# A change to a kernel

A Trainium2 kernel in raw Bass. Each change is traced through the code before it is run; then its result is given, and at the end why.

## The inputs

From the reference program:

~~~python
kernel_name = 'mk_decoder_postln_d1_seqx_r4_ea8e71'
~~~

The reference program's inputs, by name, type and shape:

~~~text
x: float32 [32, 256, 256]
ctx_1024: float32 [32, 256, 256]
mask_Bx1x1xS2_ik0: int32 [32, 1, 1, 256]
L0_attn_wq: float32 [256, 256]
L0_attn_wk: float32 [256, 256]
L0_attn_wv: float32 [256, 256]
L0_xattn_Wq: float32 [256, 256]
L0_xattn_bq: float32 [256]
L0_xattn_Wk: float32 [256, 256]
L0_xattn_bk: float32 [256]
L0_xattn_Wv: float32 [256, 256]
L0_xattn_bv: float32 [256]
L0_xattn_Wo: float32 [256, 256]
L0_xattn_bo: float32 [256]
L0_ffn_router_w: float32 [256, 8]
L0_ffn_router_b: float32 [8]
L0_ffn_w1: float32 [8, 256, 1024]
L0_ffn_b1: float32 [8, 1024]
L0_ffn_w2: float32 [8, 1024, 256]
L0_ffn_b2: float32 [8, 256]
~~~

## The kernel

This version passes the check below. Parts that the changes do not touch are left out, as marked.

~~~python
import functools
from contextlib import ExitStack
import numpy as np
import concourse.bass as bass
from concourse import mybir
F32 = mybir.dt.float32
BF16 = mybir.dt.bfloat16
U32 = mybir.dt.uint32
I32 = mybir.dt.int32
ALU = mybir.AluOpType
ACT = mybir.ActivationFunctionType
AX = mybir.AxisListType
P = 128
D = 256
H = 16
R = D // H
S = 256
T2 = S // P
# ... lines 19 to 22 left out
SCALE = 1.0 / 4.0
MASK_VALUE = -1.0e9 / SCALE
# ... lines 25 to 27 left out
DUOS = H // 2
S_BANKS, W_BANKS = 2, 4
SELF, CROSS = 0, 1
Q, K = 0, 1
E = 8
# ... lines 33 to 35 left out
TOKENS = 32 * S
CAP = -(-32 * S * 5 // (E * 4))
ROWS = E * CAP
# ... lines 39 to 42 left out
HALF = CHUNK // 2
# ... lines 44 to 52 left out
        self.sem, self.per = sem, per
    def count(self, b, k=None):
        return b * self.per + (self.per if k is None else k)
    def due(self, b, k=None):
        value = self.count(b, k)
        return not isinstance(value, int) or value > 0
# ... lines 59 to 77 left out
def attend(nc, first_weights, x_rows, x_cols, ctx_cols, mask_cols, w_self, w_cross, biases, tables, router, x2_out,
# ... lines 79 to 81 left out
    with ctx:
# ... lines 83 to 86 left out
        def both(name, per_self, per_cross=None):
            return [steps(name + "_self", per_self), steps(name + "_cross", per_cross or per_self)]
# ... lines 89 to 104 left out
        src = [sb("xT", [P, KD, S]), sb("ctxT", [P, KD, S])]
# ... lines 106 to 110 left out
        stack = [sb(f"stack{t}", [P, 2, GROUPS_OF_4, S]) for t in (SELF, CROSS)]
# ... lines 112 to 114 left out
        prob = sb("prob", [P, H, 2 * S])
        outT = [sb(f"outT{t}", [P, 4, S]) for t in (SELF, CROSS)]
# ... lines 117 to 119 left out
        stats = sb("stats", [P, T2, 6])
# ... lines 121 to 126 left out
        x1T = sb("x1T", [P, KD, S])
        att2 = sb("att2", [P, T2, D])
        attT = sb("attT", [P, KD, S])
# ... lines 130 to 132 left out
        x2T = sb("x2T", [P, KD, S])
        fill = sb("fill", [P, SPARE, ROW])
        send = sb("send", [P, 2, TOP, T2, ROW])
        lg = sb("lg", [P, T2, E])
        best = sb("best", [P, T2, E])
        which = sb("which", [P, T2, E], U32)
        below = sb("below", [P, T2, E])
        grown = sb("grown", [P, T2, E])
# ... lines 141 to 143 left out
        pick = sb("pick", [P, TOP, T2, E])
        chosen = sb("chosen", [P, T2, E], BF16)
        base = sb("base", [P, TOP, T2])
        carry = sb("carry", [P, E])
        pos = sb("pos", [P, T2, E])
        at_pos = sb("at_pos", [P, TOP, T2, E])
# ... lines 150 to 154 left out
        expert = sb("expert", [P, E])
        count_i = sb("count_i", [P, SPARE], I32)
        token_i = sb("token_i", [P, T2], I32)
        expert_i = sb("expert_i", [P, E], I32)
# ... lines 159 to 162 left out
        ps_s = ctx.enter_context(nc.psum_tensor("ps_s", [P, S_BANKS, T2, S], F32))
        ps_e = ctx.enter_context(nc.psum_tensor("ps_e", [P, 2, T2, S], F32))
        ps_w = ctx.enter_context(nc.psum_tensor("ps_w", [P, W_BANKS, 512], F32))
        load_first = steps("load_first", 4 * 16)
        load_w = steps("load_w", 12 * 16)
        src_in = both("src_in", 16)
        res_in = steps("res_in", 16)
        max_in = both("max_in", 2 * 4 * 16)
        x2_sent = steps("x2_sent", 16)
        consts = steps("consts", 2)
        filled = steps("filled", 7)
        masks = steps("masks", 4)
        zeroed = steps("zeroed", 2)
        tables_made = steps("tables_made", 6)
        top = steps("top", 5)
        grew = steps("grew", 1)
        shared = steps("shared", 2)
        chose = steps("chose", 4)
        count_mm = steps("count_mm", 1)
        count_ev = steps("count_ev", 2)
        slotted = steps("slotted", 8)
        owned = steps("owned", 1)
        rows_sent = steps("rows_sent", TOP)
        gone = steps("gone", 16 * TOP * T2)
        slots_zero = ctx.enter_context(nc.semaphore("slots_zero"))
        spin_made = ctx.enter_context(nc.semaphore("spin_made"))
        v_mm = both("v_mm", 1)
        v_ev = both("v_ev", 1)
        qk_mm = both("qk_mm", 2)
        qk_ev = both("qk_ev", 6, 2)
        pad = both("pad", 2, 5)
        tr_mm = both("tr_mm", 4)
        tr_ev = both("tr_ev", 4)
        s_mm = both("s_mm", DUOS)
        s_max = both("s_max", H)
        neg_mm = both("neg_mm", 2)
        neg_ev = both("neg_ev", 2)
        e_mm = both("e_mm", DUOS)
        e_exp = both("e_exp", H)
        pv_mm = both("pv_mm", 2)
        pv_ev = both("pv_ev", 2)
        o_mm = both("o_mm", 2)
        ln = both("ln", 12, 11)
        ln_r = both("ln_r", 2)
        col_mm = both("col_mm", 1)
        col_ev = both("col_ev", 1)
        proj_mm = steps("proj_mm", 1)
        x1b_made = steps("x1b_made", 1)
        x2T_mm = steps("x2T_mm", 1)
        x2T_ev = steps("x2T_ev", 1)
        r_mm = steps("r_mm", 1)
        r_ev = steps("r_ev", 1)
        fences = {e: ctx.enter_context(nc.semaphore("fence_" + e)) for e in ("pool", "dve")}
        def slots_of(emit, eng):
            def step(i):
                emit(i, SELF, CROSS, i, i - 2)
                emit(i, CROSS, SELF, i - 1, i)
            for i in range(NB + 3):
                step(i)
        def there(b):
            return not isinstance(b, int) or 0 <= b < NB
        def score_tile(X, bX, Y, bY, m):
            return ps_e if m % 2 == 1 and not there(bY) else ps_s
        def shift_tile(X, bX, Y, bY, m):
            return ps_s if m % 2 == 1 and not there(bX) else ps_e
        def before(T, b):
            other = b - 2 if T == SELF else b + 1
            return min(other, NB - 1) if isinstance(other, int) else other
        def by_head(a, t):
            return a[:, t, :].rearrange("p (m r) -> p m r", r=R)
        def max_columns(X, p):
            g, j = divmod(p, HG)
            return smax[X][:, :].rearrange("p (f j g t) -> p f j g t", f=2, j=HG, g=2)[:, g // 2, j:j + 2, g % 2, :]
# ... lines 236 to 241 left out
        for X, Y, oX, oY in ((SELF, CROSS, 0, -2), (CROSS, SELF, -1, 0)):
            a = at[X]
            for m in range(DUOS):
                if m == 0:
                    uses.append(("pv", X, 1, oX - 1))
                elif m == DUOS // 2:
# ... lines 248 to 278 left out
        def bank(name, T, k=0):
# ... lines 280 to 302 left out
        def _(sp):
# ... lines 304 to 327 left out
            def store_x2(b):
# ... lines 329 to 331 left out
                sp.dma_start(DRAMS.sums[bass.ds(b * S, S), :].rearrange("(t p) d -> p t d", p=P),
# ... lines 333 to 361 left out
            sp.wait_ge(slots_zero, (E + 1) * 16)
        @block.tensor
        def _(pe):
# ... lines 365 to 375 left out
            def take_bank(name, T, b, k=0):
                n = bank(name, T, k)
                if n in held:
                    steps_of, at_b, at_k = held[n]
                    pe.wait_ge(steps_of.sem, steps_of.count(at_b, at_k))
                held[n] = reader(name, T, b, k)
            def values(X, b, t):
# ... lines 383 to 388 left out
                for k in range(KD):
                    mm = nc.tensor.matmul(work("values", X)[:, t * D:(t + 1) * D], src[X][:, k, t * P:(t + 1) * P],
                                          wv[X][:, k, :], start=(k == 0), stop=(k == KD - 1))
                if t == T2 - 1:
                    mm.then_inc(v_mm[X].sem, 1)
            def project(Y, b, n):
                half, piece = divmod(n, 2)
# ... lines 396 to 399 left out
                out = work("project", Y, half)
                if Y == SELF:
                    mm = nc.tensor.matmul(out, src[SELF][:, piece, half * P:(half + 1) * P], wqk[SELF][:, piece, :],
                                          start=(piece == 0), stop=(piece == KD - 1))
                else:
                    part, left = ((K, src[CROSS]), (Q, x1T))[half]
                    if n == 2:
                        pe.wait_ge(col_ev[SELF].sem, col_ev[SELF].count(b))
                    for k in range(KD):
                        mm = nc.tensor.matmul(out[:, piece * D:(piece + 1) * D], left[:, k, piece * P:(piece + 1) * P],
                                              wqk[CROSS][:, k, part * D:(part + 1) * D],
                                              start=(k == 0), stop=(k == KD - 1))
                if piece == 1:
                    mm.then_inc(qk_mm[Y].sem, 1)
            def make_stack(name, Y, b, half):
                part = K if name == "stack_k" else Q
                if Y == CROSS and part == Q:
                    pe.wait_ge(qk_ev[CROSS].sem, qk_ev[CROSS].count(b))
                else:
                    pe.wait_ge(pad[Y].sem, pad[Y].count(b))
                take_bank(name, Y, b, half)
                for gg in range(2):
                    g = 2 * half + gg
                    for t in range(T2):
                        mm = nc.tensor.transpose(work(name, Y, half)[:, gg * S + t * P:gg * S + (t + 1) * P],
                                                 padded[Y][:, t, part, HG * g:HG * g + HG, :]
                                                 .rearrange("p h r -> p (h r)"), ident[:, :])
                mm.then_inc(tr_mm[Y].sem, 1)
            def strip(h, rows):
                return slice(STRIP * (h % HG), STRIP * (h % HG) + rows)
            tile_reader = {}
            def take_tile(tile, steps_of, b, m):
                if tile.name in tile_reader:
                    reads, at_b, at_k = tile_reader[tile.name]
                    pe.wait_ge(reads.sem, reads.count(at_b, at_k))
                tile_reader[tile.name] = (steps_of, b, 2 * m + 2)
            def duo(X, bX, Y, bY, m):
                if there(bX):
                    if m % 4 == 0:
                        pe.wait_ge(tr_ev[X].sem, tr_ev[X].count(bX, m // 2 + 2))
                    scores = score_tile(X, bX, Y, bY, m)
                    take_tile(scores, s_max[X], bX, m)
                if there(bY):
                    if m % 4 == 0:
                        pe.wait_ge(max_in[Y].sem, max_in[Y].count(bY, 64 + 16 * m))
                    shifted = shift_tile(X, bX, Y, bY, m)
                    take_tile(shifted, e_exp[Y], bY, m)
                for t in range(T2):
                    if there(bX):
                        for p in (2 * m, 2 * m + 1):
                            rows = strip(p, SCORE_ROWS)
                            mm = nc.tensor.matmul(scores[:, p % 2, t, :],
                                                  stack[X][rows, Q, p // HG, t * P:(t + 1) * P],
                                                  stack[X][rows, K, p // HG, :], start=True, stop=True)
                        if t == T2 - 1:
                            mm.then_inc(s_mm[X].sem, 1)
                    if there(bY):
                        for p in (2 * m, 2 * m + 1):
                            h = shifted_head(p)
                            rows = strip(h, SHIFT_ROWS)
                            mm = nc.tensor.matmul(shifted[:, p % 2, t, :],
                                                  stack[Y][rows, K, h // HG, t * P:(t + 1) * P],
                                                  stack[Y][rows, Q, h // HG, :], start=True, stop=True)
                        if t == T2 - 1:
                            mm.then_inc(e_mm[Y].sem, 1)
            def with_values(Y, b, half):
                pe.wait_ge(e_exp[Y].sem, e_exp[Y].count(b, H // 2 * (half + 1)))
                if half == 0:
                    pe.wait_ge(v_ev[Y].sem, v_ev[Y].count(b))
                take_bank("pv", Y, b, half)
                for gg in range(2):
                    for t in range(T2):
                        for j in range(HG):
                            h = HG * (2 * half + gg) + j
                            mm = nc.tensor.matmul(work("pv", Y, half)[32 * j:32 * j + 32, gg * S:(gg + 1) * S],
                                                  val[Y][:, t, h, :], prob[:, h, t * S:(t + 1) * S],
                                                  start=(t == 0), stop=(t == T2 - 1))
                mm.then_inc(pv_mm[Y].sem, 1)
            def out_rows(X, b, t):
                pe.wait_ge(pv_ev[X].sem, pv_ev[X].count(b))
                take_bank("out_rows", X, b, t)
                for g in range(4):
                    mm = nc.tensor.transpose(work("out_rows", X, t)[:, g * P:(g + 1) * P], outT[X][:, g, t * P:(t + 1) * P], ident[:, :])
                mm.then_inc(o_mm[X].sem, 1)
            def columns(X, b):
                pe.wait_ge(ln[X].sem, ln[X].count(b, 12 if X == SELF else 4))
                take_bank("columns", X, b)
                rows = x1 if X == SELF else att2
                for k in range(KD):
                    for t in range(T2):
                        mm = nc.tensor.transpose(work("columns", X)[:, k * S + t * P:k * S + (t + 1) * P],
                                                 rows[:, t, k * P:(k + 1) * P], ident[:, :])
                mm.then_inc(col_mm[X].sem, 1)
            def project_out(b):
                pe.wait_ge(col_ev[CROSS].sem, col_ev[CROSS].count(b))
                take_bank("project_out", CROSS, b)
                for t in range(T2):
                    for k in range(KD):
                        mm = nc.tensor.matmul(work("project_out", CROSS)[:, t * D:(t + 1) * D],
                                              attT[:, k, t * P:(t + 1) * P], wo[:, k, :],
                                              start=(k == 0), stop=(k == KD - 1))
                mm.then_inc(proj_mm.sem, 1)
            def x2_columns(b):
                pe.wait_ge(ln[CROSS].sem, ln[CROSS].count(b))
                take_bank("x2_columns", CROSS, b)
                for k in range(KD):
                    for t in range(T2):
                        mm = nc.tensor.transpose(work("x2_columns", CROSS)[:, k * S + t * P:k * S + (t + 1) * P],
                                                 x2[:, t, k * P:(k + 1) * P], ident[:, :])
                mm.then_inc(x2T_mm.sem, 1)
            def route(b):
                pe.wait_ge(x2T_ev.sem, x2T_ev.count(b))
                take_bank("route", CROSS, b)
                for t in range(T2):
                    for k in range(KD):
                        mm = nc.tensor.matmul(work("route", CROSS)[:, t * 8:(t + 1) * 8], x2T[:, k, t * P:(t + 1) * P],
                                              rw[:, k, :], start=(k == 0), stop=(k == KD - 1))
                mm.then_inc(r_mm.sem, 1)
            def count(b):
                if b == 0:
                    pe.wait_ge(tables_made.sem, tables_made.count(0))
                pe.wait_ge(chose.sem, chose.count(b, 3))
                take_bank("count", CROSS, b)
                out = work("count", CROSS)
                nc.tensor.matmul(out[:, 0:E], upto[:, :], chosen[:, 0, :], start=True, stop=True)
                nc.tensor.matmul(out[:, E:2 * E], upto[:, :], chosen[:, 1, :], start=True, stop=False)
                nc.tensor.matmul(out[:, E:2 * E], ones_b[:, :], chosen[:, 0, :], start=False, stop=True)
                nc.tensor.matmul(out[:, 2 * E:3 * E], ones_b[:, :], chosen[:, 0, :], start=True, stop=False)
                nc.tensor.matmul(out[:, 2 * E:3 * E], ones_b[:, :], chosen[:, 1, :], start=False, stop=True)\
                  .then_inc(count_mm.sem, 1)
            def max_rows(X, b, half):
                pe.wait_ge(s_max[X].sem, s_max[X].count(b, H // 2 * (half + 1)))
# ... lines 532 to 534 left out
            def emit(i, X, Y, bX, bY):
                a = at[X]
                for m in range(DUOS):
# ... lines 538 to 540 left out
                    elif m == DUOS // 2 and there(bY):
# ... lines 542 to 565 left out
                        make_stack("stack_k", Y, bY + 1, 0)
                    if there(bY + 1) and m == a["stack_q"]:
                        make_stack("stack_q", Y, bY + 1, 0)
                    if there(i - 3) and m == a.get("route"):
                        route(i - 3)
                    for t in range(T2):
                        if there(bX) and m == a["values"][t]:
                            values(X, bX, t)
                    if (i, X, m) in spins:
                        pe.wait_ge(s_max[CROSS].sem, s_max[CROSS].count(last))
                        pe.wait_ge(e_exp[CROSS].sem, e_exp[CROSS].count(last))
                        keep_warm(spins[i, X, m])
            for n in range(4):
                project(SELF, 0, n)
            pe.wait_ge(consts.sem, consts.count(0))
            make_stack("stack_k", SELF, 0, 0)
            make_stack("stack_q", SELF, 0, 0)
            slots_of(emit, pe)
        @block.scalar
        def _(act):
            def empty_rows(n):
                act.wait_ge(zeroed.sem, zeroed.count(0))
                if n < E:
                    act.dma_start(DRAMS.slots[n * SPARE * P:(n + 1) * SPARE * P, :]
                                  .rearrange("(k p) d -> p k d", p=P), fill[:, :, :]).then_inc(slots_zero, 16)
                else:
                    act.dma_start(DRAMS.sums[TOKENS:TOKENS + SPARE * P, :].rearrange("(k p) d -> p k d", p=P),
                                  fill[:, :, 0:D]).then_inc(slots_zero, 16)
            def stack_columns(name, Y, b, half):
                part = K if name == "stack_k" else Q
                act.wait_ge(tr_mm[Y].sem, tr_mm[Y].count(b, 2 * half + (1 if part == K else 2)))
                if part == K and e_mm[Y].due(b - 1, 4 * half + 4):
                    act.wait_ge(e_mm[Y].sem, e_mm[Y].count(b - 1, 4 * half + 4))
                nc.scalar.copy(stack[Y][:, part, 2 * half:2 * half + 2, :],
                               work(name, Y, half).rearrange("p (g s) -> p g s", g=2)).then_inc(tr_ev[Y].sem, 1)
            def exponentials(Y, b, m, shifted):
                act.wait_ge(e_mm[Y].sem, e_mm[Y].count(b, m + 1))
                if m % 4 == 0:
                    half = m // 4
                    if pv_mm[1 - Y].due(before(Y, b)):
                        act.wait_ge(pv_mm[1 - Y].sem, pv_mm[1 - Y].count(before(Y, b), half + 1))
                    if pv_mm[Y].due(b - 1):
                        act.wait_ge(pv_mm[Y].sem, pv_mm[Y].count(b - 1, half + 1))
                h = shifted_head(2 * m)
                nc.scalar.activation(prob[:, h:h + 2, :].rearrange("p h s -> p (h s)"),
                                     shifted[:, :, :, :].rearrange("p h t s -> p (h t s)"),
                                     ACT.Exp, scale=SCALE).then_inc(e_exp[Y].sem, 2)
            def out_columns(Y, b, half):
                act.wait_ge(pv_mm[Y].sem, pv_mm[Y].count(b, half + 1))
                if half == 0:
                    if o_mm[Y].due(b - 1):
                        act.wait_ge(o_mm[Y].sem, o_mm[Y].count(b - 1))
                nc.scalar.copy(outT[Y][:, 2 * half:2 * half + 2, :],
                               work("pv", Y, half).rearrange("p (g s) -> p g s", g=2)).then_inc(pv_ev[Y].sem, 1)
            def max_rows(X, b, half):
                act.wait_ge(neg_mm[X].sem, neg_mm[X].count(b, half + 1))
                if max_in[X].due(b - 1):
                    act.wait_ge(max_in[X].sem, max_in[X].count(b - 1))
                nc.scalar.copy(nrows[X][half][:, :], work("max_rows", X, half)[0:H, 0:P]).then_inc(neg_ev[X].sem, 1)
            def columns(X, b):
                act.wait_ge(col_mm[X].sem, col_mm[X].count(b))
                if X == SELF:
                    if qk_mm[CROSS].due(b - 1):
                        act.wait_ge(qk_mm[CROSS].sem, qk_mm[CROSS].count(b - 1))
                else:
                    if proj_mm.due(b - 1):
                        act.wait_ge(proj_mm.sem, proj_mm.count(b - 1))
                nc.scalar.copy((x1T if X == SELF else attT)[:, :, :],
                               work("columns", X).rearrange("p (k s) -> p k s", k=KD)).then_inc(col_ev[X].sem, 1)
            def x2_columns(b):
                act.wait_ge(x2T_mm.sem, x2T_mm.count(b))
                if r_mm.due(b - 1):
                    act.wait_ge(r_mm.sem, r_mm.count(b - 1))
                nc.scalar.copy(x2T[:, :, :], work("x2_columns", CROSS).rearrange("p (k s) -> p k s", k=KD)).then_inc(x2T_ev.sem, 1)
            def gates(b):
                act.wait_ge(top.sem, top.count(b))
                if chose.due(b - 1):
                    act.wait_ge(chose.sem, chose.count(b - 1))
                nc.scalar.activation(grown[:, :, :], below[:, :, :], ACT.Exp).then_inc(grew.sem, 1)
            def rows_to_send(b):
                act.wait_ge(ln[CROSS].sem, ln[CROSS].count(b))
                if gone.due(b - 2):
                    act.wait_ge(gone.sem, gone.count(b - 2))
                for c in range(TOP):
                    nc.scalar.copy(send[:, b % 2, c, :, 0:D], x2[:, :, :]).then_inc(rows_sent.sem, 1)
            def emit(i, X, Y, bX, bY):
                a = at[X]
                for m in range(DUOS):
                    n = (2 * i + X - 1) * DUOS + m
                    if 0 <= n <= E:
                        empty_rows(n)
                    if there(bY):
                        exponentials(Y, bY, m, shift_tile(X, bX, Y, bY, m))
                    if m == 0 and there(bX - 1):
                        out_columns(X, bX - 1, 1)
                    elif m == DUOS // 2 and there(bY):
                        out_columns(Y, bY, 0)
                    if there(bY) and m == MAX1:
                        max_rows(Y, bY, 1)
                    if there(bX) and m == STACK_K1:
                        stack_columns("stack_k", X, bX, 1)
                    if there(bX) and m == STACK_Q1:
                        stack_columns("stack_q", X, bX, 1)
                    if there(i - 3) and m == a.get("x2_columns"):
                        x2_columns(i - 3)
                    if there(bX - 1) and m == a["columns"]:
                        columns(X, bX - 1)
                    if there(bX) and m == MAX0:
                        max_rows(X, bX, 0)
                    if there(i - 3) and X == SELF and m == 5:
                        rows_to_send(i - 3)
                    if there(i - 3) and X == CROSS and m == 1:
                        gates(i - 3)
                    if there(bY + 1) and m == a["stack_k"]:
                        stack_columns("stack_k", Y, bY + 1, 0)
                    if there(bY + 1) and m == a["stack_q"]:
                        stack_columns("stack_q", Y, bY + 1, 0)
            stack_columns("stack_k", SELF, 0, 0)
            stack_columns("stack_q", SELF, 0, 0)
            slots_of(emit, act)
        @block.vector
        def _(dve):
            nc.vector.memset(spin[:, :], 1.0).then_inc(spin_made, 1)
            def masks_of_all():
                dve.wait_ge(load_w.sem, load_w.count(0))
                nc.vector.tensor_copy(mask_f[:, :], mask_i[:, :]).then_inc(masks.sem, 1)
                dve.wait_ge(masks.sem, masks.count(0, 1))
                nc.vector.tensor_scalar(hidden_f[:, :], mask_f[:, :], 0.0, None, ALU.is_equal).then_inc(masks.sem, 1)
                dve.wait_ge(masks.sem, masks.count(0, 2))
                by_tile = hidden_f[:, :].rearrange("p (b t) -> p b t", t=T2)
                nc.vector.tensor_scalar(mask_all[:, :, :, 0], by_tile, -1.0, 1.0, ALU.mult, ALU.add).then_inc(masks.sem, 1)
                nc.vector.tensor_scalar(mask_all[:, :, :, 1], by_tile, MASK_VALUE, None, ALU.mult).then_inc(masks.sem, 1)
            nc.vector.memset(padded[SELF][:, :, :, :, :], 0.0).then_inc(consts.sem, 1)
            dve.wait_ge(consts.sem, consts.count(0, 1))
            for t in range(T2):
                nc.vector.memset(padded[SELF][:, t, Q, :, MASK_ROW], 1.0)
                last = nc.vector.memset(padded[SELF][:, t, K, :, MAX_ROW], -1.0)
            last.then_inc(consts.sem, 1)
            dve.wait_ge(load_first.sem, load_first.count(0))
            def maxima(X, b, p, scores):
                dve.wait_ge(s_mm[X].sem, s_mm[X].count(b, p // 2 + 1))
                if p % (H // 2) == 0:
                    if neg_mm[X].due(b - 1, p // (H // 2) + 1):
                        dve.wait_ge(neg_mm[X].sem, neg_mm[X].count(b - 1, p // (H // 2) + 1))
                nc.vector.tensor_reduce(max_columns(X, p), scores[:, :, :, :], AX.X, ALU.max)\
                  .then_inc(s_max[X].sem, 2)
            def values(X, b):
                dve.wait_ge(v_mm[X].sem, v_mm[X].count(b))
                if pv_mm[X].due(b - 1):
                    dve.wait_ge(pv_mm[X].sem, pv_mm[X].count(b - 1))
                rows = work("values", X).rearrange("p (t h r) -> p t h r", t=T2, h=H)
                if X == SELF:
                    nc.vector.tensor_copy(val[X][:, :, :, 0:R], rows).then_inc(v_ev[X].sem, 1)
                else:
                    bias = bias_v[:, :].rearrange("p (h r) -> p h r", h=H).unsqueeze(1).to_broadcast([P, T2, H, R])
                    nc.vector.tensor_tensor(val[X][:, :, :, 0:R], rows, bias, ALU.add).then_inc(v_ev[X].sem, 1)
            def cross_part(b, half):
                part = (K, Q)[half]
                dve.wait_ge(qk_mm[CROSS].sem, qk_mm[CROSS].count(b, half + 1))
                rows = work("project", CROSS, half).rearrange("p (t h r) -> p t h r", t=T2, h=H)
                bias = bias_qk[:, part * D:(part + 1) * D].rearrange("p (h r) -> p h r", h=H).unsqueeze(1)\
                    .to_broadcast([P, T2, H, R])
                if part == K:
                    if pad[CROSS].due(b - 1):
                        dve.wait_ge(pad[CROSS].sem, pad[CROSS].count(b - 1))
                    out = keys[:, :, :].rearrange("p t (h r) -> p t h r", h=H)
                else:
                    if tr_mm[CROSS].due(b - 1):
                        dve.wait_ge(tr_mm[CROSS].sem, tr_mm[CROSS].count(b - 1))
                    out = padded[CROSS][:, :, Q, :, 0:R]
                nc.vector.tensor_tensor(out, rows, bias, ALU.add).then_inc(qk_ev[CROSS].sem, 1)
            def turn(b, t):
                dve.wait_ge(qk_mm[SELF].sem, qk_mm[SELF].count(b, t + 1))
                if pad[SELF].due(b - 1):
                    dve.wait_ge(pad[SELF].sem, pad[SELF].count(b - 1))
                pairs = work("project", SELF, t).rearrange("p (h c r) -> p h c r", c=2, r=R // 2)
                cos = rope_c[:, t, :].unsqueeze(1).to_broadcast([P, 2 * 2 * H, R // 2])
                sin = rope_s[:, t, :].unsqueeze(1).to_broadcast([P, 2 * H, R // 2])
# ... lines 744 to 749 left out
                nc.vector.tensor_tensor(turned[:, :, 1, :], pairs[:, :, 0, :], sin, ALU.mult).then_inc(qk_ev[SELF].sem, 1)
            def mean_and_variance(X, b, done, rows, st):
                s = ln[X]
                dve.wait_ge(s.sem, s.count(b, done))
                for t in range(T2):
                    nc.vector.bn_stats(st[:, t, :], rows[:, t, :]).then_inc(s.sem, 1)
                dve.wait_ge(s.sem, s.count(b, done + 2))
                dve.sem_inc(fences["dve"])
                for t in range(T2):
                    nc.vector.bn_aggr(mv[X][:, t, :], st[:, t, :]).then_inc(s.sem, 1)
            def normalise(X, b, rows, out):
                s = ln[X]
                dve.wait_ge(ln_r[X].sem, ln_r[X].count(b))
                for t in range(T2):
                    nc.vector.tensor_scalar(out[:, t, :], rows[:, t, :], mv[X][:, t, 0:1], rstd[X][:, t:t + 1],
                                            ALU.subtract, ALU.mult).then_inc(s.sem, 1)
            def divide(X, b, t):
                s, dst = ln[X], (att, att2)[X]
                dve.wait_ge(o_mm[X].sem, o_mm[X].count(b, t + 1))
                heads = work("out_rows", X, t).rearrange("p (h r) -> p h r", h=H)
                if t == 0:
                    if col_mm[X].due(b - 1):
                        dve.wait_ge(col_mm[X].sem, col_mm[X].count(b - 1))
                    if s.due(b - 1):
                        dve.wait_ge(s.sem, s.count(b - 1))
                    if ln[1 - X].due(before(X, b)):
                        dve.wait_ge(ln[1 - X].sem, ln[1 - X].count(before(X, b), 4))
                nc.vector.reciprocal(rden[:, t, :], heads[:, :, R]).then_inc(s.sem, 1)
                dve.wait_ge(s.sem, s.count(b, 2 * t + 1))
                nc.vector.tensor_tensor(dst[:, t, :].rearrange("p (h r) -> p h r", h=H), heads[:, :, 0:R],
                                        rden[:, t, :].unsqueeze(2).to_broadcast([P, H, R]), ALU.mult)\
                  .then_inc(s.sem, 1)
            def first_norm(b):
                dve.wait_ge(res_in.sem, res_in.count(b))
                dve.wait_ge(ln[SELF].sem, ln[SELF].count(b, 4))
                for t in range(T2):
                    nc.vector.tensor_tensor(y[:, t, :], att[:, t, :], x_res[:, t, :], ALU.add).then_inc(ln[SELF].sem, 1)
                mean_and_variance(SELF, b, 6, y, stats)
            def first_normed(b):
                if col_mm[SELF].due(b - 1):
                    dve.wait_ge(col_mm[SELF].sem, col_mm[SELF].count(b - 1))
                if x1b_made.due(b - 1):
                    dve.wait_ge(x1b_made.sem, x1b_made.count(b - 1))
                normalise(SELF, b, y, x1)
            def second_norm(b):
                dve.wait_ge(proj_mm.sem, proj_mm.count(b))
                dve.wait_ge(x1b_made.sem, x1b_made.count(b))
                nc.vector.tensor_tensor(y2[:, :, :].rearrange("p t d -> p (t d)"), work("project_out", CROSS),
                                        x1b[:, :, :].rearrange("p t d -> p (t d)"), ALU.add).then_inc(ln[CROSS].sem, 1)
                mean_and_variance(CROSS, b, 5, y2, stats2)
            def second_normed(b):
                if x2_sent.due(b - 1):
                    dve.wait_ge(x2_sent.sem, x2_sent.count(b - 1))
                if x2T_mm.due(b - 1):
                    dve.wait_ge(x2T_mm.sem, x2T_mm.count(b - 1))
                if rows_sent.due(b - 1):
                    dve.wait_ge(rows_sent.sem, rows_sent.count(b - 1))
                normalise(CROSS, b, y2, x2)
            def routing_logits(b):
                dve.wait_ge(r_mm.sem, r_mm.count(b))
                if chose.due(b - 1):
                    dve.wait_ge(chose.sem, chose.count(b - 1))
                nc.vector.tensor_tensor(lg[:, :, :], work("route", CROSS)[:, 0:T2 * E].rearrange("p (t e) -> p t e", e=E),
                                        rb[:, :].unsqueeze(1).to_broadcast([P, T2, E]), ALU.add).then_inc(r_ev.sem, 1)
                dve.wait_ge(r_ev.sem, r_ev.count(b))
                dve.sem_inc(fences["dve"])
                for t in range(T2):
                    nc.vector.max(best[:, t, :], lg[:, t, :]).then_inc(top.sem, 1)
                dve.wait_ge(top.sem, top.count(b, 2))
                dve.sem_inc(fences["dve"])
                for t in range(T2):
                    nc.vector.max_index(which[:, t, :], best[:, t, :], lg[:, t, :]).then_inc(top.sem, 1)
                nc.vector.tensor_tensor(below[:, :, :], best[:, :, :], best[:, :, 0:1].to_broadcast([P, T2, E]),
                                        ALU.subtract).then_inc(top.sem, 1)
            def shares(b):
# ... lines 825 to 827 left out
                nc.vector.tensor_reduce(total[:, :], grown[:, :, :], AX.X, ALU.add).then_inc(shared.sem, 1)
                dve.wait_ge(shared.sem, shared.count(b, 1))
                nc.vector.reciprocal(share[:, :], total[:, :]).then_inc(shared.sem, 1)
            def choose(b):
# ... lines 832 to 838 left out
                nc.vector.tensor_tensor(pick[:, :, :, :].rearrange("p c t e -> p t c e"),
                                        expert[:, :].unsqueeze(1).unsqueeze(1).to_broadcast([P, T2, TOP, E]),
                                        which[:, :, 0:TOP].unsqueeze(3).to_broadcast([P, T2, TOP, E]), ALU.is_equal)\
# ... lines 842 to 847 left out
                  .then_inc(chose.sem, 1)
                nc.vector.tensor_scalar(base[:, :, :], which[:, :, 0:TOP].rearrange("p t c -> p c t"), float(CAP), None,
                                        ALU.mult).then_inc(chose.sem, 1)
            def positions(b):
                dve.wait_ge(count_mm.sem, count_mm.count(b))
                if slotted.due(b - 1):
                    dve.wait_ge(slotted.sem, slotted.count(b - 1))
                    dve.wait_ge(count_ev.sem, count_ev.count(b - 1))
                ps = work("count", CROSS)
                nc.vector.scalar_tensor_tensor(pos[:, :, :], ps[:, 0:T2 * E].rearrange("p (t e) -> p t e", e=E), -1.0,
                                               carry[:, :].unsqueeze(1).to_broadcast([P, T2, E]), ALU.add, ALU.add)\
                  .then_inc(count_ev.sem, 1)
                dve.wait_ge(count_ev.sem, count_ev.count(b, 1))
                nc.vector.tensor_tensor(carry[:, :], carry[:, :], ps[:, T2 * E:(T2 + 1) * E], ALU.add)\
                  .then_inc(count_ev.sem, 1)
            def own_positions(b):
                dve.wait_ge(slotted.sem, slotted.count(b, 1))
                nc.vector.tensor_reduce(own[:, :, :], at_pos[:, :, :, :], AX.X, ALU.add).then_inc(owned.sem, 1)
            def emit(i, X, Y, bX, bY):
                for p in range(H):
                    if i == 0 and X == SELF and p == 5:
                        masks_of_all()
                        dve.wait_ge(filled.sem, filled.count(0))
                    if there(bX) and p % 2 == 0:
                        maxima(X, bX, p, score_tile(X, bX, Y, bY, p // 2))
                    if X == SELF:
                        if there(i - 3) and p == 1:
                            second_normed(i - 3)
                        if there(bX - 1) and p == 3:
                            divide(SELF, bX - 1, 0)
                            divide(SELF, bX - 1, 1)
                        if there(bX - 1) and p == 5:
                            first_norm(bX - 1)
                        if there(bX - 1) and p == 7:
                            first_normed(bX - 1)
                        if there(bY + 1) and p == 9:
                            cross_part(bY + 1, 0)
                        if there(bY + 1) and p == 11:
                            cross_part(bY + 1, 1)
                        if there(bX) and p == 15:
                            values(SELF, bX)
                    else:
                        if there(i - 3) and p == 1:
                            routing_logits(i - 3)
                        if there(bX - 1) and p == 3:
                            divide(CROSS, bX - 1, 0)
                            divide(CROSS, bX - 1, 1)
                        if there(bY + 1) and p == 5:
                            turn(bY + 1, 0)
                        if there(bY + 1) and p == 7:
                            turn(bY + 1, 1)
                        if there(i - 3) and p == 9:
                            shares(i - 3)
                            choose(i - 3)
                        if there(i - 3) and p == 13:
                            positions(i - 3)
                        if there(bX - 1) and p == 13:
                            second_norm(bX - 1)
                        if there(bX) and p == 15:
                            values(CROSS, bX)
                        if there(i - 3) and p == 15:
                            own_positions(i - 3)
            turn(0, 0)
            turn(0, 1)
            slots_of(emit, dve)
        @block.gpsimd
        def _(pool):
# ... lines 915 to 924 left out
            def masked_keys(b):
# ... lines 926 to 933 left out
                for t in range(T2):
                    nc.gpsimd.tensor_copy(padded[CROSS][:, t, K, :, MASK_ROW],
# ... lines 936 to 938 left out
                for t in range(T2):
                    nc.gpsimd.tensor_scalar(padded[CROSS][:, t, K, :, 0:R], by_head(keys, t), mask_now[:, t, 0:1],
# ... lines 941 to 955 left out
            def tables_for_routing():
# ... lines 957 to 959 left out
                nc.gpsimd.iota(expert_i[:, :], [[1, E]], base=0, channel_multiplier=0)
# ... lines 961 to 988 left out
            def place(b):
# ... lines 990 to 993 left out
                nc.gpsimd.tensor_scalar(token[:, :], token[:, :], float(S), None, ALU.add).then_inc(s.sem, 1)
# ... lines 995 to 1005 left out
            def scatter(b):
                pool.wait_ge(slotted.sem, slotted.count(b))
                pool.wait_ge(rows_sent.sem, rows_sent.count(b))
                pool.wait_ge(slots_zero, (E + 1) * 16)
# ... lines 1010 to 1035 left out
            def other_constants():
# ... lines 1037 to 1040 left out
                for t in range(T2):
                    nc.gpsimd.memset(padded[CROSS][:, t, Q, :, MASK_ROW], 1.0)
                    last = nc.gpsimd.memset(padded[CROSS][:, t, K, :, MAX_ROW], -1.0)
# ... lines 1044 to 1065 left out
    def count(self, q, parity):
        return q * (self.per // 2) + (self.per - parity * (self.per // 2))
    def due(self, q):
        return not isinstance(q, int) or q >= 0
# ... lines 1070 to 1108 left out
def run_experts(nc, ctx, weights, out):
# ... lines 1110 to 1122 left out
    ps_t = ctx.enter_context(nc.psum_tensor("m_ps_t", [P, 2, 512], F32))
    ps_h = ctx.enter_context(nc.psum_tensor("m_ps_h", [P, 4, 512], F32))
    ps_o = ctx.enter_context(nc.psum_tensor("m_ps_o", [P, 2, 512], F32))
# ... lines 1126 to 1215 left out
    def _(pe):
        pe.wait_ge(id_in, 16)
        def to_columns(q, u, c):
# ... lines 1219 to 1224 left out
            for k in range(KD):
                mm = nc.tensor.transpose(ps_t[:, c % 2, k * P:(k + 1) * P], rows[:, u, c, k * P:(k + 1) * P],
                                         ident[:, :])
            mm.then_inc(t_mm.sem, 1)
        def hidden(q, u, pe_, e):
# ... lines 1230 to 1232 left out
            for m in range(FT):
                for half in range(2):
# ... lines 1235 to 1240 left out
                    for k in range(KD):
                        mm = nc.tensor.matmul(ps_h[:, n % 4, 0:HALF], w1_sb[:, pe_, k, m * P:(m + 1) * P],
                                              cols[:, u, k, half * HALF:(half + 1) * HALF],
                                              start=(k == 0), stop=(k == KD - 1))
                    mm.then_inc(h_mm.sem, 1)
                if 0 <= m - 2 < CT and q + 1 < CHUNKS:
                    to_columns(q + 1, 1 - u, m - 2)
        def output(q, pe_):
            for c in range(CT):
# ... lines 1250 to 1254 left out
                for k in range(FT):
                    if c == 0:
                        pe.wait_ge(h_ev.sem, h_ev.count(q, 2 * k + 2))
                    mm = nc.tensor.matmul(ps_o[:, c % 2, 0:D], hid[:, k, c * P:(c + 1) * P], w2_sb[:, pe_, k, :],
                                          start=(k == 0), stop=(k == FT - 1))
                mm.then_inc(o_mm.sem, 1)
# ... lines 1261 to 1267 left out
    def _(act):
# ... lines 1269 to 1280 left out
        for q in range(GROUPS):
            act.wait_ge(inv.sem, inv.count(q))
            for g in range(GT):
                nc.scalar.activation(out_tile[:, q, g, :], out_tile[:, q, g, :], ACT.Identity, bias=shift[:, q, g:g + 1],
                                     scale=rstd[:, q, g:g + 1]).then_inc(normed.sem, 1)
# ... lines 1286 to 1323 left out
def rope_tables():
    inverse = (1.0 / 10000.0 ** (np.arange(0, R, 2, dtype=np.float32) / np.float32(R))).astype(np.float32)
    angle = np.outer(np.arange(S, dtype=np.float32), inverse).astype(np.float32)
    return np.cos(angle), np.sin(angle)
def program(nc, a, out):
    NB = 32
    x2_dram = nc.dram_tensor("x2_dram", (NB, S, D), F32).ap()
# ... lines 1331 to 1333 left out
    with ExitStack() as ctx:
# ... lines 1335 to 1337 left out
        logits = ctx.enter_context(nc.sbuf_tensor("logits", [P, NB, T2, E], F32))
# ... lines 1339 to 1347 left out
def kernel(**inputs):
# ... lines 1349 to 1355 left out
    arrays = {
# ... lines 1357 to 1373 left out
        "b1": array("L0_ffn_b1").reshape(E, FT, P).transpose(0, 2, 1),
# ... lines 1375 to 1380 left out
        "rank": np.arange(E, 0, -1).astype(np.float32),
        "first_slot": (np.arange(E) * CAP).astype(np.float32),
# ... lines 1383 to 1389 left out
    out = nc.dram_tensor("out_0", (32, S, D), F32, kind="ExternalOutput").ap()
# ... lines 1391 to 1393 left out
~~~

## The check

Each version is built for the chip and then run in the instruction-level simulator with its race detector on. The run must end, and the outputs must be finite and agree with the reference within bounds. A version can fail by a data race, a semaphore race, a deadlock, NaN or inf, wrong values, a read of memory that it has not written, or a refusal by the build. The simulator fills memory that was never written with NaN and refuses most reads of bytes that still belong to an earlier tile.

## Change 1, to the kernel above

~~~diff
--- before.py
+++ after.py
@@ -193,11 +193,11 @@
         pad = both("pad", 2, 5)
         tr_mm = both("tr_mm", 4)
         tr_ev = both("tr_ev", 4)
-        s_mm = both("s_mm", DUOS)
+        s_mm = both("s_mm", T2 * DUOS)
         s_max = both("s_max", H)
         neg_mm = both("neg_mm", 2)
         neg_ev = both("neg_ev", 2)
-        e_mm = both("e_mm", DUOS)
+        e_mm = both("e_mm", T2 * DUOS)
         e_exp = both("e_exp", H)
         pv_mm = both("pv_mm", 2)
         pv_ev = both("pv_ev", 2)
@@ -428,31 +428,32 @@
             def strip(h, rows):
                 return slice(STRIP * (h % HG), STRIP * (h % HG) + rows)
             tile_reader = {}
-            def take_tile(tile, steps_of, b, m):
-                if tile.name in tile_reader:
-                    reads, at_b, at_k = tile_reader[tile.name]
+            def take_tile(tile, t, steps_of, b, m):
+                if (tile.name, t) in tile_reader:
+                    reads, at_b, at_k = tile_reader[tile.name, t]
                     pe.wait_ge(reads.sem, reads.count(at_b, at_k))
-                tile_reader[tile.name] = (steps_of, b, 2 * m + 2)
+                tile_reader[tile.name, t] = (steps_of, b, T2 * m + t + 1)
             def duo(X, bX, Y, bY, m):
                 if there(bX):
                     if m % 4 == 0:
                         pe.wait_ge(tr_ev[X].sem, tr_ev[X].count(bX, m // 2 + 2))
                     scores = score_tile(X, bX, Y, bY, m)
-                    take_tile(scores, s_max[X], bX, m)
                 if there(bY):
                     if m % 4 == 0:
                         pe.wait_ge(max_in[Y].sem, max_in[Y].count(bY, 64 + 16 * m))
                     shifted = shift_tile(X, bX, Y, bY, m)
-                    take_tile(shifted, e_exp[Y], bY, m)
-                for t in range(T2):
+                for t in range(T2):
+                    if there(bX):
+                        take_tile(scores, t, s_max[X], bX, m)
+                    if there(bY):
+                        take_tile(shifted, t, e_exp[Y], bY, m)
                     if there(bX):
                         for p in (2 * m, 2 * m + 1):
                             rows = strip(p, SCORE_ROWS)
                             mm = nc.tensor.matmul(scores[:, p % 2, t, :],
                                                   stack[X][rows, Q, p // HG, t * P:(t + 1) * P],
                                                   stack[X][rows, K, p // HG, :], start=True, stop=True)
-                        if t == T2 - 1:
-                            mm.then_inc(s_mm[X].sem, 1)
+                        mm.then_inc(s_mm[X].sem, 1)
                     if there(bY):
                         for p in (2 * m, 2 * m + 1):
                             h = shifted_head(p)
@@ -460,8 +461,7 @@
                             mm = nc.tensor.matmul(shifted[:, p % 2, t, :],
                                                   stack[Y][rows, K, h // HG, t * P:(t + 1) * P],
                                                   stack[Y][rows, Q, h // HG, :], start=True, stop=True)
-                        if t == T2 - 1:
-                            mm.then_inc(e_mm[Y].sem, 1)
+                        mm.then_inc(e_mm[Y].sem, 1)
             def with_values(Y, b, half):
                 pe.wait_ge(e_exp[Y].sem, e_exp[Y].count(b, H // 2 * (half + 1)))
                 if half == 0:
@@ -594,12 +594,11 @@
             def stack_columns(name, Y, b, half):
                 part = K if name == "stack_k" else Q
                 act.wait_ge(tr_mm[Y].sem, tr_mm[Y].count(b, 2 * half + (1 if part == K else 2)))
-                if part == K and e_mm[Y].due(b - 1, 4 * half + 4):
-                    act.wait_ge(e_mm[Y].sem, e_mm[Y].count(b - 1, 4 * half + 4))
+                if part == K and e_mm[Y].due(b - 1, T2 * (4 * half + 4)):
+                    act.wait_ge(e_mm[Y].sem, e_mm[Y].count(b - 1, T2 * (4 * half + 4)))
                 nc.scalar.copy(stack[Y][:, part, 2 * half:2 * half + 2, :],
                                work(name, Y, half).rearrange("p (g s) -> p g s", g=2)).then_inc(tr_ev[Y].sem, 1)
             def exponentials(Y, b, m, shifted):
-                act.wait_ge(e_mm[Y].sem, e_mm[Y].count(b, m + 1))
                 if m % 4 == 0:
                     half = m // 4
                     if pv_mm[1 - Y].due(before(Y, b)):
@@ -607,9 +606,10 @@
                     if pv_mm[Y].due(b - 1):
                         act.wait_ge(pv_mm[Y].sem, pv_mm[Y].count(b - 1, half + 1))
                 h = shifted_head(2 * m)
-                nc.scalar.activation(prob[:, h:h + 2, :].rearrange("p h s -> p (h s)"),
-                                     shifted[:, :, :, :].rearrange("p h t s -> p (h t s)"),
-                                     ACT.Exp, scale=SCALE).then_inc(e_exp[Y].sem, 2)
+                for t in range(T2):
+                    act.wait_ge(e_mm[Y].sem, e_mm[Y].count(b, T2 * m + t + 1))
+                    nc.scalar.activation(prob[:, h:h + 2, t * S:(t + 1) * S], shifted[:, :, t, :],
+                                         ACT.Exp, scale=SCALE).then_inc(e_exp[Y].sem, 1)
             def out_columns(Y, b, half):
                 act.wait_ge(pv_mm[Y].sem, pv_mm[Y].count(b, half + 1))
                 if half == 0:
@@ -703,12 +703,13 @@
             last.then_inc(consts.sem, 1)
             dve.wait_ge(load_first.sem, load_first.count(0))
             def maxima(X, b, p, scores):
-                dve.wait_ge(s_mm[X].sem, s_mm[X].count(b, p // 2 + 1))
                 if p % (H // 2) == 0:
                     if neg_mm[X].due(b - 1, p // (H // 2) + 1):
                         dve.wait_ge(neg_mm[X].sem, neg_mm[X].count(b - 1, p // (H // 2) + 1))
-                nc.vector.tensor_reduce(max_columns(X, p), scores[:, :, :, :], AX.X, ALU.max)\
-                  .then_inc(s_max[X].sem, 2)
+                for t in range(T2):
+                    dve.wait_ge(s_mm[X].sem, s_mm[X].count(b, p + t + 1))
+                    nc.vector.tensor_reduce(max_columns(X, p)[:, :, t], scores[:, :, t, :], AX.X, ALU.max)\
+                      .then_inc(s_max[X].sem, 1)
             def values(X, b):
                 dve.wait_ge(v_mm[X].sem, v_mm[X].count(b))
                 if pv_mm[X].due(b - 1):
~~~

### Trace

1. The diff, hunk by hunk.
 - Semaphores: `s_mm` and `e_mm` go from `DUOS` = 8 to `T2 * DUOS` = 16 steps per batch.
 - `take_tile`: readers are kept per `(tile.name, t)`, with target `T2 * m + t + 1` instead of `2 * m + 2`.
 - `duo`: the take moves inside the `t` loop, and each `t` now increments `s_mm` / `e_mm`. It touches `ps_s` and `ps_e`.
 - `stack_columns`: the `e_mm` count is multiplied by `T2`.
 - `exponentials`: one activation over both `t` becomes two, each with its own wait and an increment of 1. It touches `prob` and `shifted`.
 - `maxima`: one reduce becomes two, each with its own wait and an increment of 1. It touches `smax` and `scores`.

2. Counts of `s_mm`. In duo m the increments bring the batch count to 2m+1 after t=0 and 2m+2 after t=1. `maxima` runs for even p = 2m and waits `p + t + 1`.
 - m=0: 1, then 2.
 - m=3 (p=6): 7, then 8.
 - m=7 (p=14): 15, then 16, which equals `per`.
 For batch b, `count` adds 16b. The producer and this consumer agree.

3. Counts of `e_mm`. `exponentials` waits `T2 * m + t + 1`: 1, 2 at m=0 and 15, 16 at m=7. `stack_columns` for half 0 needs the duos m=0..3 of batch b-1 done, which is 8 increments, and `T2 * (4 * 0 + 4)` is 8. Half 1 gives 16. For b=0, `due(-1, 8)` is -16+8 = -8 and `due(-1, 16)` is 0, so neither waits, as -4 and 0 did before. Lines left out could wait on these semaphores with a partial k; nothing is assumed about them.

4. Counts of `s_max` and `e_exp`. Both keep H = 16 per batch: 8 duos times two increments of 1. After m=3 the count is 8, which is what the `max_rows` wait on `H // 2 * (half + 1)` and the `with_values` wait need. Since one engine increments each semaphore in order, 8 still means duos 0..3 complete. This closes.

5. Shapes of the new operands. `max_columns(X, p)` is [P, 2, T2], since `j:j + 2` keeps two heads and `g % 2` is dropped. `[:, :, t]` is [P, 2]. The input `scores[:, :, t, :]` is [P, 2, 256], and reducing X gives [P, 2]. The activation writes `prob[:, h:h + 2, t * S:(t + 1) * S]`, [P, 2, 256], from `shifted[:, :, t, :]`, the same shape. The old flattened order h, t, s put t at offset t*256 inside each head's 512, so the destination bytes match. ScalarE and VectorE may both read PSUM, and both outputs go to SBUF. The values are right if the reads are clean.

6. Where does each `t` live in PSUM? `ps_s` is `[P, S_BANKS, T2, S]` F32 = 2 x 2 x 256 x 4 = 4096 bytes per partition, two 2 KiB banks. Index `p % 2` steps 2048 bytes, so it picks the bank; `t` steps 1024 bytes, half a bank. Thus t=0 is columns 0..255 of both banks, and t=1 is columns 256..511 of the same two banks. `ps_e` is the same. The change therefore splits ownership inside a bank, not between banks.

7. Does anything keep PE's t=1 write away from DVE's t=0 read? Trace step i=0, X=SELF, bX=0, bY=-2, so `there(bY)` is false. Duo m=0 uses `ps_s`.
 - t=0: `take_tile` finds no entry and stores (s_max, 0, 1). The matmuls for p=0 write bank 0 columns 0..255, and those for p=1 write bank 1 columns 0..255. `mm.then_inc(s_mm[X].sem, 1)` brings `s_mm` to 1.
 - t=1: the key `("ps_s", 1)` is absent, so PE waits for nothing. It writes bank 0 columns 256..511, then bank 1 columns 256..511, over all 128 partitions, directly behind.
 - DVE, finished with `turn(0, 0)` and `turn(0, 1)`, which had to precede the stacks, is parked on `dve.wait_ge(s_mm[X].sem, s_mm[X].count(b, p + t + 1))` with target 1. When that passes it reads `scores[:, :, 0, :]`, bank 0 and then bank 1.
 The wait for 2 comes only before the second reduce. Nothing orders the first reduce against the t=1 matmuls.

8. Does a different address in the bank excuse it? The Trainium skill (PSUM) says a TensorE write and a VectorE read on one bank and quadrant at the same time collide even at disjoint columns, are not arbitrated, and raise an error with wrong data, so guarding must be by bank. Both accesses cover all four quadrants. The two t=1 matmuls stream 256 columns each right after the t=0 increment, while the reduce reads 512 elements from the same banks, so the overlap is met in practice, not merely allowed. The removed shape had one increment at `t == T2 - 1` and one take of the whole tile, which kept the engines apart. The suspicion becomes a finding at the very first duo.

9. The reverse side. When `ps_s` is reused by a later duo, PE's t=0 take waits only for s_max of the earlier t=0, for instance count 1. DVE may then still be reading t=1 of those two banks while PE writes t=0 into them. This is a second unordered pair of the same kind.

10. The ScalarE side. Once `there(bY)` holds, the `e_mm` increment after t=0 releases an activation reading `shifted[:, :, 0, :]` while PE goes on to t=1 in the same two banks. It is the same fault with a different engine, met later.

11. Could `start=True` on t=1 hurt t=0's data? It clears bits over the bank, not data, and each product is a single start-and-stop matmul, so no partial sum is lost. That does not add a fault.

12. A cycle? PE's t=1 take waits for an earlier duo's reader at t=1. That reader waits only on that earlier duo's own t=1 matmul, already issued on PE. The moved takes add no edge to a later instruction. No deadlock follows from the printed lines.

13. Weighing. Counts, shapes and addresses agree, so wrong values from indexing, a refusal and a hang are unlikely. The fault met first is step 7: batch 0, duo 0, a VectorE read of t=0 unordered against the TensorE write of t=1 in banks 0 and 1 of `ps_s`. Steps 9 and 10 repeat it later. The forecast is a race report for a PSUM bank conflict.

Verdict before the run: it fails with a data race (chance of passing: 6 in 100).

### Result

The version failed with a data race.

~~~text
PsumBankConflict: PSUM bank conflict (core 0): DVE READ(ps_s) and the earlier PE WRITE(ps_s) both use PSUM bank 0, partitions 0-31, and nothing orders them: the earlier instruction is PE instruction #27 and engine DVE is only synchronized with PE instructions through #26.
Prior Instruction I-1163 :  PE Matmult out=[dt.float32@ps_s_set+256:[[1024, 128], [1, 256]]] in=[dt.float32@stack0_set+1024:[[2048, 17], [1, 256]], dt.float32@stack0_set+128:[[2048, 17], [1, 128]]] start_tensor_calc=True stop_tensor_calc=True tile_size=(32, 128) tile_position=(0, 0) 
Current Instruction I-19042 : DVE TensorReduce wait:S[s_mm_self]>=1 out=[dt.float32@smax0_set:[[32, 128], [4, 2]]] in=[dt.float32@ps_s_set:[[1024, 128], [512, 2], [1, 256]]] op=AluOpType.max axis=AxisListType.X  update:S[s_max_self]++1
~~~

## Trying a fix

Step 7 found this fault. The reduce waiting for `s_mm_self` at 1 reads bank 0 of `ps_s`, while PE #27 writes element 256 onward there: head 0, `t` = 1. Steps 9 and 10's pairs share it; handing over whole head banks cures all three.

~~~diff
--- before.py
+++ after.py
@@ -443,11 +443,12 @@
                         pe.wait_ge(max_in[Y].sem, max_in[Y].count(bY, 64 + 16 * m))
                     shifted = shift_tile(X, bX, Y, bY, m)
-                for t in range(T2):
+                for j in range(2):
+                    p = 2 * m + j
                     if there(bX):
-                        take_tile(scores, t, s_max[X], bX, m)
+                        take_tile(scores, j, s_max[X], bX, m)
                     if there(bY):
-                        take_tile(shifted, t, e_exp[Y], bY, m)
+                        take_tile(shifted, j, e_exp[Y], bY, m)
                     if there(bX):
-                        for p in (2 * m, 2 * m + 1):
+                        for t in range(T2):
                             rows = strip(p, SCORE_ROWS)
                             mm = nc.tensor.matmul(scores[:, p % 2, t, :],
@@ -456,5 +457,5 @@
                         mm.then_inc(s_mm[X].sem, 1)
                     if there(bY):
-                        for p in (2 * m, 2 * m + 1):
+                        for t in range(T2):
                             h = shifted_head(p)
                             rows = strip(h, SHIFT_ROWS)
@@ -607,7 +608,7 @@
                         act.wait_ge(pv_mm[Y].sem, pv_mm[Y].count(b - 1, half + 1))
                 h = shifted_head(2 * m)
-                for t in range(T2):
-                    act.wait_ge(e_mm[Y].sem, e_mm[Y].count(b, T2 * m + t + 1))
-                    nc.scalar.activation(prob[:, h:h + 2, t * S:(t + 1) * S], shifted[:, :, t, :],
+                for j in range(2):
+                    act.wait_ge(e_mm[Y].sem, e_mm[Y].count(b, 2 * m + j + 1))
+                    nc.scalar.activation(prob[:, h + j, :], shifted[:, j, :, :].rearrange("p t s -> p (t s)"),
                                          ACT.Exp, scale=SCALE).then_inc(e_exp[Y].sem, 1)
             def out_columns(Y, b, half):
@@ -707,7 +708,7 @@
                     if neg_mm[X].due(b - 1, p // (H // 2) + 1):
                         dve.wait_ge(neg_mm[X].sem, neg_mm[X].count(b - 1, p // (H // 2) + 1))
-                for t in range(T2):
-                    dve.wait_ge(s_mm[X].sem, s_mm[X].count(b, p + t + 1))
-                    nc.vector.tensor_reduce(max_columns(X, p)[:, :, t], scores[:, :, t, :], AX.X, ALU.max)\
+                for j in range(2):
+                    dve.wait_ge(s_mm[X].sem, s_mm[X].count(b, p + j + 1))
+                    nc.vector.tensor_reduce(max_columns(X, p)[:, j, :], scores[:, j, :, :], AX.X, ALU.max)\
                       .then_inc(s_max[X].sem, 1)
             def values(X, b):
~~~

Each increment now follows both `t` products of one head, which fill one bank; the next matmuls use the other. Takes guard banks separately, and two steps per duo keep every printed total. Each bank receives one row strip per duo, so no second strip writes it before the reader is done. The remaining risks are a left-out wait on `s_mm` or `e_mm` with its old count, and the new operand shapes; both look small. Chance of passing: 86 in 100.

The patched version passed the check.

The pass confirms the printed counts and operand shapes of this version, which was not run on a chip. The patch cures the fault: increment, read and take each cover one head's bank, for `s_mm` and `e_mm` alike. It gives up the split by `t`: a reader now starts only after both `t` products of a head. PE may still fill the second head's bank while the first head's bank is read. The try's "the next matmuls use the other" holds within one tile: where both `there(bX)` and `there(bY)` hold, the matmuls right after the `s_mm` increment go to `shifted`, in the other tile, and only then to the other bank of `scores`. No run tested the ScalarE hunk alone, and no other printed place needs mending.

## Why change 1 failed

The rule that decides is the Trainium skill's (PSUM): two engines must be ordered per bank and quadrant, whatever the address. Before the change, the single increment at `t == T2 - 1` came after every write to both banks, and one take of the whole tile waited for every read of them. A chip would be harmed whenever the two accesses overlap: the skill page gives an error and mostly wrong read data. That was not run here.

The trace in hindsight. The forecast was right. Step 7 decided it, with step 6 giving the half-bank layout.

Step 12 is false: "That reader waits only on that earlier duo's own t=1 matmul". `maxima` also waits on `neg_mm` at p=0 and p=8, and `exponentials` on `pv_mm` at m=0 and m=4. Its deadlock conclusion is therefore not shown by that argument.

Step 8's "met in practice" was not run; the message shows missing order, not overlap in time. In step 7, that the turns "had to precede the stacks" rests likely on left-out Pool lines.

Steps 9 and 10 name sound further pairs. No message covers them. The patched version has neither, since its takes and its reads both go by head, and so by bank.

To carry over. When a change lets one engine read part of a PSUM tile while TensorE fills the rest, compute the byte step of the split index: if it is under 2 KiB, both parts can share a bank, and the reader's wait must cover every write that TensorE makes to that bank and quadrant before the bank is taken again. TensorE's wait before that next write must likewise cover every read of that bank and quadrant.
